# Cross-attention with head mixing, layer norms and capacity-routed expert feed-forward

A Trainium2 kernel in raw Bass, and a series of changes to it. Each change is traced through the code, then its result is given.

The preparation folds the projection and head-mixing weights with the context into `Am` and `Bm`, in 52 bank fills that the tensor engine makes and the scalar and vector engines copy out in turn. A software pipeline over 16 row tiles then computes attention, the residual, the norms and the routing scores `S`; each engine runs its own stages at offsets from a common step `s`, on buffer halves picked by parity. In the routing pipeline the vector engine searches, for each of 8 experts, the threshold that admits 256 tokens not yet taken. Pool gathers those rows, the tensor and scalar engines run the two feed-forward products, and Pool scatters the results. `steps` unrolls the edges of both pipelines and puts the middle in register loops, and semaphores whose counts follow the absolute step index order the engines.

## The inputs

The reference program's inputs, by name, type and shape:

~~~text
x: float32 [2, 1024, 256]
ctx_1024: float32 [2, 64, 256]
L0_xattn_Wq: float32 [256, 16, 64]
L0_xattn_Wk: float32 [256, 16, 64]
L0_xattn_Wv: float32 [256, 16, 64]
L0_xattn_Wth1: float32 [16, 16]
L0_xattn_Wth2: float32 [16, 16]
L0_xattn_Wo: float32 [16, 64, 256]
L0_ffn_centroids: float32 [8, 256]
L0_ffn_ln_g: float32 [256]
L0_ffn_ln_b: float32 [256]
L0_ffn_w1: float32 [8, 256, 1024]
L0_ffn_b1: float32 [8, 1024]
L0_ffn_w2: float32 [8, 1024, 256]
L0_ffn_b2: float32 [8, 256]
~~~

## The kernel

This version passes the check below.

~~~python
import concourse.bass as bass
from concourse import mybir
from contextlib import ExitStack
P = 128
B, Q, C = 2, 1024, 256
K, H, D = 64, 16, 64
T = B * Q // P
CC = C // P
HD = H * D
K8 = 8
KG = K // K8
GROUPS = B * KG
COLS = H * K
E, F = 8, 1024
FC = F // P
CAP = B * Q // E
ST = CAP // P
ROUNDS, BITS = 8, 4
TH = 2 ** BITS - 1
LO = 16
EPS = 1e-5
TAKEN = -3.0e38
C_ID, C_TRI, C_I8, C_IOTA, C_TOK, C_SM, C_EX, C_ONE, C_END = 0, 128, 256, 264, 280, 296, 312, 440, 441
def build(nc, x, ctxT, wqT, wk, wv, wo, wth1, wth2T, centT, gb, w1, b1, w2, b2, consts, iconsts, out):
    f32, bf16, i32 = mybir.dt.float32, mybir.dt.bfloat16, mybir.dt.int32
    ALU, ACT, AX = mybir.AluOpType, mybir.ActivationFunctionType, mybir.AxisListType
    ds = bass.ds
    rows_dram = nc.dram_tensor("rows_scratch", (B * Q, 2 * C), f32, kind="Internal").ap()
    with ExitStack() as top:
        def sb(name, shape, dt=f32, ctx=top):
            return ctx.enter_context(nc.sbuf_tensor(name, shape, dt))
        def sem(name):
            return top.enter_context(nc.semaphore(name))
        bank = [top.enter_context(nc.psum_tensor(f"bank{i}", [P, 512], f32)) for i in range(8)]
        cst = sb("cst", [P, C_END])
        ics = sb("ics", [P, ROUNDS * TH], i32)
        tri_b = sb("tri_b", [P, P], bf16)
        ones_b = sb("ones_b", [P, P], bf16)
        cent = sb("cent", [P, CC, E])
        gbs = sb("gbs", [P, 2, CC])
        b1s = sb("b1s", [P, E * FC])
        b2s = sb("b2s", [P, E, C])
        mhalf = sb("mhalf", [P, T])
        ident = cst[:, C_ID:C_ID + P]
        iota = cst[:, C_IOTA:C_IOTA + LO]
        tok = cst[:, C_TOK:C_TOK + T]
        smask = cst[:, C_SM:C_SM + LO]
        expand = cst[0:LO, C_EX:C_EX + P]
        xs = sb("xs", [P, T, C])
        Am = sb("Am", [P, B, CC, COLS])
        Bm = sb("Bm", [P, GROUPS, C])
        bst = sb("bst", [P, T, 6])
        mv1 = sb("mv1", [P, T, 2])
        r1 = sb("r1", [P, T])
        xn = sb("xn", [P, 2, C])
        xnT = sb("xnT", [P, 2, C])
        pr = sb("pr", [P, 2, COLS])
        mxh = sb("mxh", [P, 2, 2, H])
        mx = sb("mx", [P, 2, H])
        sm = sb("sm", [P, 2, H])
        rs = sb("rs", [P, 2, H])
        pT = sb("pT", [P, 2, COLS])
        x1 = sb("x1", [P, 2, C])
        bst2 = sb("bst2", [P, 2, 6])
        mv2 = sb("mv2", [P, 2, 2])
        sc = sb("sc", [P, 2, 8])
        row = sb("row", [P, 2, 2 * C])
        yTs = sb("yTs", [P, 2, C])
        S = sb("S", [P, E, T])
        M = sb("M", [P, T])
        pen = sb("pen", [P, T])
        cmpb = sb("cmpb", [P, TH, T], bf16)
        cntb = sb("cntb", [P, TH], bf16)
        ok = sb("ok", [P, TH])
        jf = sb("jf", [P, 1])
        shi = sb("shi", [P, 1], i32)
        neg = sb("neg", [P, 1], i32)
        jc = sb("jc", [P, 1])
        bits = sb("bits", [P, 2], i32)
        cand = sb("cand", [P, TH], i32)
        GE = sb("GE", [P, 2 * T], bf16)
        INC = sb("INC", [P, 2 * T], bf16)
        EXC = sb("EXC", [P, 2 * T], bf16)
        one_b = sb("one_b", [P, 2 * T], bf16)
        SEL = sb("SEL", [P, 2 * T])
        SLT = sb("SLT", [P, 2 * T])
        slot = sb("slot", [P, T], i32)
        shl = sb("shl", [P, 2, T], i32)
        Loh = sb("Loh", [P, T, LO])
        Hoh = sb("Hoh", [P, T, LO])
        Htk = sb("Htk", [P, T, LO])
        Rt = sb("Rt", [LO, LO])
        Rx = sb("Rx", [P, LO])
        idf = sb("idf", [P, 2, ST])
        idx = sb("idx", [P, 2, ST], i32)
        with ExitStack() as prep:
            ctx_s = sb("ctx_s", [P, CC, B * K], f32, prep)
            wqT_s = sb("wqT_s", [P, HD // P, C], f32, prep)
            wk_s = sb("wk_s", [P, CC, HD], f32, prep)
            wv_s = sb("wv_s", [P, CC, HD], f32, prep)
            wo_s = sb("wo_s", [P, HD // P, C], f32, prep)
            kvT = sb("kvT", [P, 2, HD // P, B * K], f32, prep)
            AB = sb("AB", [P, CC, GROUPS, H, K8], f32, prep)
            ABT = sb("ABT", [P, 2, GROUPS, C], f32, prep)
            wrep = sb("wrep", [P, 2, H], f32, prep)
            mix = sb("mix", [P, 2, H, K8], f32, prep)
        G = sb("G", [P, 2, ST, 2 * C])
        yT = sb("yT", [P, 2, CC, CAP])
        w1s = sb("w1s", [P, 2, CC, F])
        w2s = sb("w2s", [P, 2, FC, C])
        hT = sb("hT", [P, 2, FC, CAP])
        s_in = {n: sem("in_" + n) for n in ("cst", "ctx", "wk", "wv", "wq", "wo", "rep", "small", "x")}
        s_consts, s_mix = sem("consts_made"), sem("mix_made")
        s_fill, s_evA, s_evD = sem("bank_filled"), sem("filled_copied_act"), sem("filled_copied_dve")
        s_bn1, s_mv1, s_ve1, s_r1 = sem("x_stats"), sem("x_mean_var"), sem("x_var_eps"), sem("x_rstd")
        s_xn, s_xT, s_xTs = sem("xn_made"), sem("xn_transposed"), sem("xnT_copied")
        s_lg, s_mx, s_sub, s_exp = sem("logits_made"), sem("max_made"), sem("max_subtracted"), sem("exp_made")
        s_sum, s_rc, s_pn = sem("sum_made"), sem("recip_made"), sem("probs_made")
        s_pT, s_pTs = sem("probs_transposed"), sem("probsT_copied")
        s_pv, s_x1, s_bn2, s_mv2 = sem("attn_made"), sem("x1_made"), sem("x1_stats"), sem("x1_mean_var")
        s_ln, s_yn, s_res = sem("ln_steps"), sem("yn_made"), sem("residual_made")
        s_row = [sem("row_stored_even"), sem("row_stored_odd")]
        s_yT, s_yTs, s_scp, s_sc = sem("yn_transposed"), sem("ynT_copied"), sem("scores_in_psum"), sem("scores_made")
        r_m, r_cmp, r_cnt, r_tot = sem("masked_scores"), sem("compared"), sem("counted"), sem("totals_made")
        r_j, r_jc, r_v, r_neg, r_bits, r_cand = (sem("r_" + n) for n in ("j", "jc", "shifted", "neg", "bits", "cand"))
        r_ge, r_inc, r_exc, r_rank, r_sel = sem("r_ge"), sem("r_inc"), sem("r_exc"), sem("r_rank"), sem("r_sel")
        r_slt, r_slot, r_hl, r_pen1, r_pen = sem("r_slt"), sem("r_slot"), sem("r_hl"), sem("r_pen1"), sem("r_pen")
        r_oh, r_hoh, r_R, r_Rt, r_Rx, r_Rxm = sem("r_oh"), sem("r_hoh"), sem("r_R"), sem("r_Rt"), sem("r_Rx"), sem("r_Rxm")
        r_idf, r_idx = sem("r_idf"), sem("r_idx")
        e_w1 = [sem("w1_even"), sem("w1_odd")]
        e_w2 = [sem("w2_even"), sem("w2_odd")]
        e_g = [sem(f"gathered{i}") for i in range(4)]
        e_gT, e_yT, e_h, e_hs = sem("rows_transposed"), sem("rowsT_copied"), sem("hidden_in_psum"), sem("hidden_made")
        e_o, e_rb, e_fin = sem("expert_out"), sem("residual_bias"), sem("rows_final")
        e_out = [sem(f"rows_scattered{i}") for i in range(4)]
        block = top.enter_context(nc.Block())
        def wait(eng, s, val):
            if isinstance(val, int) and val <= 0:
                return
            eng.wait_ge(s, val)
        def wait_alone(eng, s, val):
            wait(eng, s, val)
            if not isinstance(val, int):
                eng.nop(nofuse=True)
        def steps(eng, first, loop_from, loop_to, last, step):
            for i in range(first, loop_from):
                step(i, i % 2)
            with eng.Fori(loop_from, loop_to - 1, 2) as i:
                step(i, loop_from % 2)
                step(i + 1, 1 - loop_from % 2)
            for i in range(loop_to, last):
                step(i, i % 2)
        def live(t, n=T):
            return not isinstance(t, int) or 0 <= t < n
        def par(t, u, lag):
            return (u - lag) % 2
        A_FIRST, A_LOOP, A_LOOP_END, A_LAST = -1, 7, 15, T + 4
        R_FIRST, R_LOOP, R_LOOP_END, R_LAST = 0, 3, 7, E + 2
        FILLS = 52
        def wait_copied(eng, f):
            wait(eng, s_evA, f // 2 + 1)
            wait(eng, s_evD, (f + 1) // 2)
        def copy_fill(f, do):
            src = bank[f % 8]
            if f < 2:
                do(kvT[:, 0, 4 * f:4 * f + 4, :], src[:].rearrange("p (j n) -> p j n", j=4), D ** -0.5)
            elif f < 4:
                do(kvT[:, 1, 4 * (f - 2):4 * (f - 2) + 4, :], src[:].rearrange("p (j n) -> p j n", j=4), None)
            elif f < 36:
                side, g = (f - 4) // 16, (f - 4) % 16
                if g < 8:
                    cc, odd, m = g // 4, g % 4 // 2, g % 2
                    dst = AB[:, cc, :, :, :].rearrange("p g (m o) k -> p m o g k", o=2)[:, 4 * m:4 * m + 4, odd, :, :]
                    do(dst, src[:].rearrange("p (m g k) -> p m g k", m=4, g=GROUPS), None)
                else:
                    do(ABT[:, side, 2 * (g - 8):2 * (g - 8) + 2, :], src[:].rearrange("p (g c) -> p g c", g=2), None)
            elif f < 44:
                g = f - 36
                do(Am[:, g // 4, g % 4 // 2, (g % 2) * 512:(g % 2 + 1) * 512], src[:], None)
            else:
                g = f - 44
                do(Bm[:, 2 * g:2 * g + 2, :], src[:].rearrange("p (g c) -> p g c", g=2), None)
        @block.sync
        def _(sp):
            sp.dma_start(cst[:], consts).then_inc(s_in["cst"], 16)
            sp.dma_start(ctx_s[:], ctxT.rearrange("(c p) n -> p c n", p=P)).then_inc(s_in["ctx"], 16)
            sp.dma_start(wk_s[:], wk.rearrange("(c p) n -> p c n", p=P)).then_inc(s_in["wk"], 16)
            sp.dma_start(wqT_s[:], wqT.rearrange("(j p) n -> p j n", p=P)).then_inc(s_in["wq"], 16)
            sp.dma_start(wo_s[:], wo.rearrange("(j p) n -> p j n", p=P)).then_inc(s_in["wo"], 16)
            sp.dma_start(ics[:], iconsts).then_inc(s_in["small"], 16)
            sp.dma_start(cent[:], centT.rearrange("(c p) e -> p c e", p=P)).then_inc(s_in["small"], 16)
            sp.dma_start(gbs[:], gb.rearrange("p (a c) -> p a c", a=2)).then_inc(s_in["small"], 16)
            sp.dma_start(b1s[:], b1).then_inc(s_in["small"], 16)
            sp.dma_start(b2s[:], b2.unsqueeze(0).to_broadcast([P, E, C])).then_inc(s_in["small"], 16)
            sp.wait_ge(s_fill, FILLS)
            wait_copied(sp, FILLS - 1)
            for e in range(2):
                sp.dma_start(w1s[:, e], w1[e].rearrange("(c p) f -> p c f", p=P)).then_inc(e_w1[e], 16)
                sp.dma_start(w2s[:, e], w2[e].rearrange("(c p) f -> p c f", p=P)).then_inc(e_w2[e], 16)
            def store_row(s, u):
                t = s - 5
                if live(t):
                    v = par(t, u, 5)
                    wait(sp, s_yn, t + 1)
                    wait(sp, s_res, t + 1)
                    sp.dma_start(rows_dram[ds(t * P, P), :], row[:, v, :]).then_inc(s_row[v], 16)
            steps(sp, A_FIRST, A_LOOP, A_LOOP_END, A_LAST + 1, store_row)
            def load_w(k, u):
                if live(k, E):
                    v = u
                    wait(sp, e_h, FC // 2 * (k - 1))
                    sp.dma_start(w1s[:, v], w1[ds(k, 1)].rearrange("e (c p) f -> p (e c) f", p=P)).then_inc(e_w1[v], 16)
                    wait(sp, e_o, ST * (k - 1))
                    sp.dma_start(w2s[:, v], w2[ds(k, 1)].rearrange("e (c p) f -> p (e c) f", p=P)).then_inc(e_w2[v], 16)
            steps(sp, 2, 2, 8, 8, load_w)
        @block.gpsimd
        def _(pool):
            for o, src in ((0, wth1), (1, wth2T)):
                for k in range(K8):
                    pool.dma_start(wrep[k:P:K8, o, :], src).then_inc(s_in["rep"], 16)
            nc.gpsimd.memset(mhalf[:], -0.5).then_inc(s_consts, 1)
            nc.gpsimd.memset(pen[:], 0.0).then_inc(s_consts, 1)
            nc.gpsimd.memset(one_b[:], 1.0).then_inc(s_consts, 1)
            nc.gpsimd.memset(ones_b[:], 1.0).then_inc(s_consts, 1)
            pool.wait_ge(s_consts, 4)
            pool.wait_ge(s_ve1, 1)
            nc.gpsimd.tensor_tensor(r1[:], r1[:], mhalf[:], ALU.pow).then_inc(s_r1, 1)
            def attn(s, u):
                t = s - 1
                if live(t):
                    v = par(t, u, 1)
                    wait(pool, s_exp, t + 1)
                    wait_alone(pool, s_rc, t + 1)
                    p4 = pr[:, v, :].rearrange("p (g i k) -> p g i k", g=KG, i=H)
                    pool_mul = nc.gpsimd.tensor_tensor(
                        p4, p4, rs[:, v, :].unsqueeze(1).unsqueeze(3).to_broadcast([P, KG, H, K8]), ALU.mult)
                    pool_mul.then_inc(s_pn, 1)
                t = s - 3
                if live(t):
                    v = par(t, u, 3)
                    c = [sc[:, v, n:n + 1] for n in range(8)]
                    m, var = mv2[:, v, 0:1], mv2[:, v, 1:2]
                    wait(pool, s_mv2, t + 1)
                    wait(pool, s_yn, t - 1)
                    wait_alone(pool, s_res, t - 1)
                    n = 9 * t
                    nc.gpsimd.tensor_scalar(c[0], var, 1.0, EPS, ALU.mult, ALU.add).then_inc(s_ln, 1)
                    wait_alone(pool, s_ln, n + 1)
                    nc.gpsimd.tensor_tensor(c[1], c[0], mhalf[:, 0:1], ALU.pow).then_inc(s_ln, 1)
                    wait_alone(pool, s_ln, n + 2)
                    nc.gpsimd.tensor_scalar(c[2], var, c[1], c[1], ALU.mult, ALU.mult).then_inc(s_ln, 1)
                    wait_alone(pool, s_ln, n + 3)
                    nc.gpsimd.tensor_scalar(c[3], c[2], 1.0, EPS, ALU.mult, ALU.add).then_inc(s_ln, 1)
                    wait_alone(pool, s_ln, n + 4)
                    nc.gpsimd.tensor_tensor(c[4], c[3], mhalf[:, 0:1], ALU.pow).then_inc(s_ln, 1)
                    wait_alone(pool, s_ln, n + 5)
                    nc.gpsimd.tensor_scalar(c[5], c[4], c[1], 1.0, ALU.mult, ALU.mult).then_inc(s_ln, 1)
                    wait_alone(pool, s_ln, n + 6)
                    nc.gpsimd.tensor_scalar(c[6], m, c[5], -1.0, ALU.mult, ALU.mult).then_inc(s_ln, 1)
                    nc.gpsimd.tensor_scalar(c[7], m, c[1], -1.0, ALU.mult, ALU.mult).then_inc(s_ln, 1)
                    nc.gpsimd.tensor_scalar(c[3], c[1], 1.0, 1.0, ALU.mult, ALU.add).then_inc(s_ln, 1)
            steps(pool, A_FIRST, A_LOOP, A_LOOP_END, A_LAST, attn)
            for v in range(2):
                pool.wait_ge(s_row[v], 16 * T // 2)
            pool.wait_ge(s_in["small"], 80)
            def gather(e, v, f):
                wait(pool, r_idx, e + 1)
                for a in range(ST):
                    wait_alone(pool, e_out[2 * v + a], 16 * (e // 2))
                for a in range(ST):
                    pool.indirect_dma_start(
                        out=G[:, v, a, :], out_offset=None, in_=rows_dram,
                        in_offset=bass.IndirectOffsetOnAxis(ap=idx[:, v, a:a + 1], axis=0),
                    ).then_inc(e_g[2 * v + a], 16)
            def bias(e, v, h):
                for a in range(ST):
                    wait_alone(pool, e_g[2 * v + a], 16 * h)
                    nc.gpsimd.tensor_tensor(G[:, v, a, C:], G[:, v, a, C:],
                                            b2s[:, ds(e, 1), :].rearrange("p e c -> p (e c)"), ALU.add).then_inc(e_rb, 1)
            def scatter(e, v):
                for a in range(ST):
                    wait_alone(pool, e_fin, ST * e + a + 1)
                    pool.indirect_dma_start(
                        out=out, out_offset=bass.IndirectOffsetOnAxis(ap=idx[:, v, a:a + 1], axis=0),
                        in_=G[:, v, a, C:], in_offset=None).then_inc(e_out[2 * v + a], 16)
            def experts(k, u):
                if live(k - 2, E):
                    scatter(k - 2, u)
                if live(k - 1, E):
                    v = 1 - u
                    gather(k - 1, v, None)
                    bias(k - 1, v, (k + 1) // 2)
            steps(pool, R_FIRST, R_LOOP, R_LOOP_END, R_LAST, experts)
            for i in range(4):
                pool.wait_ge(e_out[i], 16 * E // 2)
        @block.scalar
        def _(act):
            act.dma_start(wv_s[:], wv.rearrange("(c p) n -> p c n", p=P)).then_inc(s_in["wv"], 16)
            act.dma_start(xs[:], x.rearrange("(t p) c -> p t c", p=P)).then_inc(s_in["x"], 16)
            for f in range(0, FILLS, 2):
                def do(dst, src, scale):
                    nc.scalar.activation(dst, src, ACT.Copy, scale=1.0 if scale is None else scale).then_inc(s_evA, 1)
                act.wait_ge(s_fill, f + 1)
                copy_fill(f, do)
            act.wait_ge(s_in["small"], 80)
            def attn(s, u):
                t = s - 1
                if live(t):
                    v = par(t, u, 1)
                    wait(act, s_sub, 2 * t + 2)
                    nc.scalar.activation(pr[:, v, :], pr[:, v, :], ACT.Exp).then_inc(s_exp, 1)
                t = s + 1
                if live(t):
                    v = par(t, u, -1)
                    wait(act, s_xT, t + 1)
                    wait(act, s_lg, t - 1)
                    nc.scalar.activation(xnT[:, v, :], bank[7][:, 0:C], ACT.Copy).then_inc(s_xTs, 1)
                t = s - 2
                if live(t):
                    v = par(t, u, 2)
                    wait(act, s_pv, t - 1)
                    for g in range(2):
                        wait(act, s_pT, 2 * t + g + 1)
                        nc.scalar.activation(pT[:, v, g * 512:(g + 1) * 512], bank[4 + g][:], ACT.Copy).then_inc(s_pTs, 1)
                t = s - 4
                if live(t):
                    v = par(t, u, 4)
                    wait(act, s_yT, t + 1)
                    wait(act, s_scp, t - 1)
                    for c in range(CC):
                        nc.scalar.activation(yTs[:, v, c * P:(c + 1) * P], bank[7][:, c * P:(c + 1) * P], ACT.Identity,
                                             scale=gbs[:, 0, c:c + 1], bias=gbs[:, 1, c:c + 1]).then_inc(s_yTs, 1)
                t = s - 3
                if live(t):
                    v = par(t, u, 3)
                    wait(act, s_ln, 9 * t + 9)
                    wait(act, s_x1, t + 1)
                    wait(act, s_row[v], 16 * (t // 2))
                    wait(act, s_yT, t - 1)
                    nc.scalar.activation(row[:, v, 0:C], x1[:, v, :], ACT.Identity, scale=sc[:, v, 5:6],
                                         bias=sc[:, v, 6:7]).then_inc(s_yn, 1)
            steps(act, A_FIRST, A_LOOP, A_LOOP_END, A_LAST, attn)
            def rows(e, v):
                wait(act, e_gT, e + 1)
                for c in range(CC):
                    nc.scalar.activation(yT[:, v, c, :], bank[0][:, c * CAP:(c + 1) * CAP], ACT.Identity,
                                         scale=gbs[:, 0, c:c + 1], bias=gbs[:, 1, c:c + 1]).then_inc(e_yT, 1)
            def hidden(e, v, g):
                wait(act, e_h, FC // 2 * e + g + 1)
                for h in range(2):
                    f = 2 * g + h
                    nc.scalar.activation(hT[:, v, f, :], bank[1 + g % 3][:, h * CAP:(h + 1) * CAP], ACT.Gelu_apprx_tanh,
                                         bias=b1s[:, ds(e * FC + f, 1)]).then_inc(e_hs, 1)
            def experts(k, u):
                if live(k - 1, E):
                    v = 1 - u
                    wait(act, e_h, FC // 2 * (k - 2))
                    rows(k - 1, v)
                    wait(act, e_o, ST * (k - 2))
                    for g in range(FC // 2):
                        hidden(k - 1, v, g)
            steps(act, R_FIRST, R_LOOP, R_LOOP_END, R_LAST, experts)
        @block.vector
        def _(dve):
            dve.wait_ge(s_in["cst"], 16)
            dve.wait_ge(s_in["rep"], 16 * 2 * K8)
            for o in range(2):
                nc.vector.tensor_tensor(mix[:, o], wrep[:, o, :].unsqueeze(2).to_broadcast([P, H, K8]),
                                        cst[:, C_I8:C_I8 + K8].unsqueeze(1).to_broadcast([P, H, K8]), ALU.mult).then_inc(s_mix, 1)
            nc.vector.tensor_copy(tri_b[:], cst[:, C_TRI:C_TRI + P]).then_inc(s_mix, 1)
            def do(dst, src, scale):
                nc.vector.tensor_copy(dst, src).then_inc(s_evD, 1) if scale is None else \
                    nc.vector.tensor_scalar(dst, src, scale, None, ALU.mult).then_inc(s_evD, 1)
            for f in range(1, FILLS, 2):
                dve.wait_ge(s_fill, f + 1)
                copy_fill(f, do)
                if f == 3:
                    dve.wait_ge(s_in["x"], 16)
                    for t in range(T):
                        nc.vector.bn_stats(bst[:, t, :], xs[:, t, :]).then_inc(s_bn1, 1)
                    for t in range(T):
                        dve.wait_ge(s_bn1, t + 1)
                        nc.vector.bn_aggr(mv1[:, t, :], bst[:, t, :]).then_inc(s_mv1, 1)
                    dve.wait_ge(s_mv1, T)
                    nc.vector.tensor_scalar(r1[:], mv1[:, :, 1], EPS, None, ALU.add).then_inc(s_ve1, 1)
            dve.wait_ge(s_r1, 1)
            def attn(s, u):
                t = s + 1
                if live(t):
                    v = par(t, u, -1)
                    wait(dve, s_xT, t - 1)
                    nc.vector.tensor_scalar(xn[:, v, :], xs[:, ds(t, 1), :].rearrange("p t c -> p (t c)"),
                                            mv1[:, ds(t, 1), 0], r1[:, ds(t, 1)],
                                            ALU.subtract, ALU.mult).then_inc(s_xn, 1)
                t = s - 1
                if live(t):
                    v = par(t, u, 1)
                    wait(dve, s_exp, t + 1)
                    nc.vector.tensor_reduce(sm[:, v, :], pr[:, v, :].rearrange("p (g i k) -> p i g k", g=KG, i=H),
                                            AX.XY, ALU.add).then_inc(s_sum, 1)
                    wait(dve, s_sum, t + 1)
                    wait(dve, s_pn, t - 1)
                    nc.vector.reciprocal(rs[:, v, :], sm[:, v, :]).then_inc(s_rc, 1)
                t = s - 3
                if live(t):
                    v = par(t, u, 3)
                    wait(dve, s_pv, t + 1)
                    wait(dve, s_yn, t - 1)
                    wait(dve, s_res, t - 1)
                    nc.vector.tensor_tensor(x1[:, v, :], bank[6][:, 0:C],
                                            xs[:, ds(t, 1), :].rearrange("p t c -> p (t c)"), ALU.add).then_inc(s_x1, 1)
                    wait(dve, s_x1, t + 1)
                    nc.vector.bn_stats(bst2[:, v, :], x1[:, v, :]).then_inc(s_bn2, 1)
                    wait(dve, s_bn2, t + 1)
                    wait_alone(dve, s_ln, 9 * (t - 1))
                    nc.vector.bn_aggr(mv2[:, v, :], bst2[:, v, :]).then_inc(s_mv2, 1)
                t = s - 4
                if live(t):
                    v = par(t, u, 4)
                    wait(dve, s_ln, 9 * t + 9)
                    wait(dve, s_row[v], 16 * (t // 2))
                    nc.vector.tensor_scalar(row[:, v, C:], x1[:, v, :], sc[:, v, 3:4], sc[:, v, 7:8],
                                            ALU.mult, ALU.add).then_inc(s_res, 1)
                t = s
                if live(t):
                    v = par(t, u, 0)
                    lg = [bank[2 * v][:], bank[2 * v + 1][:]]
                    wait(dve, s_lg, t + 1)
                    for g in range(2):
                        nc.vector.tensor_reduce(mxh[:, v, g, :], lg[g].rearrange("p (g i k) -> p i g k", i=H, k=K8),
                                                AX.XY, ALU.max).then_inc(s_mx, 1)
                    wait(dve, s_mx, 3 * t + 2)
                    nc.vector.tensor_tensor(mx[:, v, :], mxh[:, v, 0, :], mxh[:, v, 1, :], ALU.max).then_inc(s_mx, 1)
                    wait(dve, s_mx, 3 * t + 3)
                    wait(dve, s_pT, 2 * (t - 1))
                    for g in range(2):
                        nc.vector.tensor_tensor(
                            pr[:, v, g * 512:(g + 1) * 512].rearrange("p (g i k) -> p g i k", i=H, k=K8),
                            lg[g].rearrange("p (g i k) -> p g i k", i=H, k=K8),
                            mx[:, v, :].unsqueeze(1).unsqueeze(3).to_broadcast([P, KG // 2, H, K8]),
                            ALU.subtract).then_inc(s_sub, 1)
                t = s - 4
                if live(t):
                    wait(dve, s_scp, t + 1)
                    nc.vector.tensor_copy(S[:, :, ds(t, 1)].rearrange("p e t -> p (e t)"),
                                          bank[7][:, C:C + E]).then_inc(s_sc, 1)
            steps(dve, A_FIRST, A_LOOP, A_LOOP_END, A_LAST, attn)
            dve.wait_ge(s_sc, T)
            dve.wait_ge(s_consts, 4)
            nc.vector.tensor_copy(M[:], S[:, 0, :]).then_inc(r_m, 1)
            def search(k, r):
                n = ROUNDS * k + r
                thr = (ics[:, 0:TH] if r == 0 else cand[:]).bitcast(f32)
                wait(dve, r_m, k + 1)
                if r > 0:
                    wait(dve, r_cand, (ROUNDS - 1) * k + r)
                nc.vector.tensor_tensor(cmpb[:], M[:].unsqueeze(1).to_broadcast([P, TH, T]),
                                        thr.unsqueeze(2).to_broadcast([P, TH, T]), ALU.is_ge).then_inc(r_cmp, 1)
                wait(dve, r_cmp, n + 1)
                wait(dve, r_tot, n)
                with nc.allow_low_precision(reason="counts of at most 16 are exact in bfloat16"):
                    nc.vector.tensor_reduce(cntb[:], cmpb[:], AX.X, ALU.add).then_inc(r_cnt, 1)
                wait(dve, r_tot, n + 1)
                nc.vector.tensor_scalar(ok[:], bank[6][:, 0:TH], float(CAP), 0.0, ALU.is_ge, ALU.add,
                                        accum_out=jf[:]).then_inc(r_j, 1)
                wait(dve, r_j, n + 1)
                a, b = (r + 1) % 2, r % 2
                if r == 0:
                    nc.vector.tensor_scalar(neg[:], jf[:], 8.0, -1.0, ALU.is_lt, ALU.mult).then_inc(r_neg, 1)
                    nc.vector.tensor_scalar(jc[:], jf[:], 8.0, -8.0, ALU.is_ge, ALU.mult).then_inc(r_jc, 1)
                    wait(dve, r_jc, k + 1)
                    nc.vector.tensor_scalar(shi[:], jf[:], jc[:], 2.0 ** 28, ALU.add, ALU.mult).then_inc(r_v, 1)
                    wait(dve, r_neg, k + 1)
                    wait(dve, r_v, n + 1)
                    nc.vector.tensor_tensor(bits[:, b:b + 1], shi[:], neg[:], ALU.bitwise_xor).then_inc(r_bits, 1)
                    wait(dve, r_bits, n + 1)
                    nc.vector.tensor_scalar(cand[:], ics[:, TH:2 * TH], bits[:, b:b + 1], None,
                                            ALU.bitwise_xor).then_inc(r_cand, 1)
                else:
                    nc.vector.tensor_scalar(shi[:], jf[:], 2.0 ** (32 - BITS * (r + 1)), None, ALU.mult).then_inc(r_v, 1)
                    wait(dve, r_v, n + 1)
                    if r < ROUNDS - 1:
                        nc.vector.tensor_scalar(cand[:], ics[:, (r + 1) * TH:(r + 2) * TH], bits[:, a:a + 1], shi[:],
                                                ALU.bitwise_xor, ALU.bitwise_xor).then_inc(r_cand, 1)
                    nc.vector.tensor_tensor(bits[:, b:b + 1], bits[:, a:a + 1], shi[:], ALU.bitwise_xor).then_inc(r_bits, 1)
            def select(k):
                th = bits[:, (ROUNDS - 1) % 2:(ROUNDS - 1) % 2 + 1].bitcast(f32)
                wait(dve, r_bits, ROUNDS * (k + 1))
                wait(dve, r_rank, k)
                nc.vector.tensor_scalar(GE[:, 0:T], M[:], th, None, ALU.is_gt).then_inc(r_ge, 1)
                nc.vector.tensor_scalar(GE[:, T:], M[:], th, None, ALU.is_equal).then_inc(r_ge, 1)
                wait(dve, r_ge, 2 * k + 2)
                nc.vector.tensor_tensor_scan(INC[:], one_b[:], GE[:], 0.0, ALU.mult, ALU.add).then_inc(r_inc, 1)
                wait(dve, r_inc, k + 1)
                nc.vector.tensor_tensor(EXC[:], INC[:], GE[:], ALU.subtract).then_inc(r_exc, 1)
                rank = bank[6][:, 32:32 + 2 * T]
                wait(dve, r_rank, k + 1)
                nc.vector.scalar_tensor_tensor(SEL[:], rank, float(CAP), GE[:], ALU.is_lt, ALU.mult).then_inc(r_sel, 1)
                wait(dve, r_sel, k + 1)
                nc.vector.scalar_tensor_tensor(SLT[:], rank, 1.0, SEL[:], ALU.add, ALU.mult).then_inc(r_slt, 1)
                nc.vector.scalar_tensor_tensor(pen[:], SEL[:, 0:T], TAKEN, pen[:], ALU.mult, ALU.add).then_inc(r_pen1, 1)
                wait(dve, r_pen1, k + 1)
                nc.vector.scalar_tensor_tensor(pen[:], SEL[:, T:], TAKEN, pen[:], ALU.mult, ALU.add).then_inc(r_pen, 1)
            def next_scores(k):
                wait(dve, r_pen, k)
                nc.vector.tensor_tensor(M[:], S[:, ds(k, 1), :].rearrange("p e t -> p (e t)"), pen[:], ALU.add).then_inc(r_m, 1)
            def tokens(k, v):
                wait(dve, r_slt, k + 1)
                nc.vector.scalar_tensor_tensor(slot[:], SLT[:, 0:T], -1.0, SLT[:, T:], ALU.add, ALU.add).then_inc(r_slot, 1)
                wait(dve, r_slot, k + 1)
                nc.vector.tensor_scalar(shl[:, 0, :], slot[:], 15, None, ALU.bitwise_and).then_inc(r_hl, 1)
                nc.vector.tensor_scalar(shl[:, 1, :], slot[:], 4, None, ALU.arith_shift_right).then_inc(r_hl, 1)
                wait(dve, r_hl, 2 * k + 2)
                wait(dve, r_R, k)
                io = iota.unsqueeze(1).to_broadcast([P, T, LO])
                nc.vector.tensor_tensor(Loh[:], io, shl[:, 0, :].unsqueeze(2).to_broadcast([P, T, LO]), ALU.is_equal).then_inc(r_oh, 1)
                nc.vector.tensor_tensor(Hoh[:], io, shl[:, 1, :].unsqueeze(2).to_broadcast([P, T, LO]), ALU.is_equal).then_inc(r_hoh, 1)
                wait(dve, r_hoh, k + 1)
                nc.vector.tensor_tensor(Htk[:], Hoh[:], tok.unsqueeze(2).to_broadcast([P, T, LO]), ALU.mult).then_inc(r_oh, 1)
                wait(dve, r_R, k + 1)
                nc.vector.tensor_copy(Rt[:], bank[7][0:LO, 0:LO]).then_inc(r_Rt, 1)
                wait(dve, r_Rx, k + 1)
                nc.vector.tensor_tensor(Rx[:], bank[7][:, 32:32 + LO], smask, ALU.mult).then_inc(r_Rxm, 1)
                wait(dve, r_Rxm, k + 1)
                nc.vector.tensor_reduce(idf[:, v, :], Rx[:].rearrange("p (a b) -> p a b", a=ST), AX.X, ALU.add).then_inc(r_idf, 1)
                wait(dve, r_idf, k + 1)
                for a in range(ST):
                    wait(dve, e_out[2 * v + a], 16 * (k // 2))
                nc.vector.tensor_copy(idx[:, v, :], idf[:, v, :]).then_inc(r_idx, 1)
            def final(e, v):
                for a in range(ST):
                    wait(dve, e_o, ST * e + a + 1)
                    wait(dve, e_rb, ST * e + a + 1)
                    nc.vector.tensor_tensor(G[:, v, a, C:], bank[4 + a][:, 0:C], G[:, v, a, C:], ALU.add).then_inc(e_fin, 1)
            def experts(k, u):
                if live(k, E) and not (isinstance(k, int) and k == 0):
                    next_scores(k)
                for r in range(ROUNDS):
                    if live(k, E):
                        search(k, r)
                    if r == ROUNDS // 2 - 1 and live(k - 2, E):
                        final(k - 2, u)
                if live(k, E):
                    select(k)
                    tokens(k, u)
            steps(dve, R_FIRST, R_LOOP, R_LOOP_END, R_LAST, experts)
        @block.tensor
        def _(pe):
            def mm(out_, l, r, start, stop):
                return nc.tensor.matmul(out_, l, r, start=start, stop=stop)
            pe.wait_ge(s_in["ctx"], 16)
            f = 0
            for side, (w, name) in enumerate(((wk_s, "wk"), (wv_s, "wv"))):
                pe.wait_ge(s_in[name], 16)
                for g in range(2):
                    for j in range(4):
                        for c in range(CC):
                            last = mm(bank[f][:, j * P:(j + 1) * P], w[:, c, (4 * g + j) * P:(4 * g + j + 1) * P],
                                      ctx_s[:, c, :], c == 0, c == CC - 1)
                    last.then_inc(s_fill, 1)
                    f += 1
            for side, (w, name) in enumerate(((wqT_s, "wq"), (wo_s, "wo"))):
                pe.wait_ge(s_in[name], 16)
                wait_copied(pe, 1 + 2 * side)
                for c in range(CC):
                    if f >= 8:
                        wait_copied(pe, f - 8 + 3)
                    for h in range(H):
                        m, o = h // 2, h % 2
                        q = slice(o * D, (o + 1) * D)
                        last = mm(bank[(f + 2 * o + m // 4) % 8][:, m % 4 * P:(m % 4 + 1) * P],
                                  w[q, m, c * P:(c + 1) * P], kvT[q, side, m, :], True, True)
                    last.then_inc(s_fill, 4)
                    f += 4
                wait_copied(pe, f - 1)
                for g in range(8):
                    wait_copied(pe, f - 8)
                    for h in range(2):
                        for c in range(CC):
                            last = nc.tensor.transpose(bank[f % 8][:, h * C + c * P:h * C + (c + 1) * P],
                                                       AB[:, c, 2 * g + h, :, :].rearrange("p h k -> p (h k)"), ident)
                    last.then_inc(s_fill, 1)
                    f += 1
            pe.wait_ge(s_mix, 3)
            for side in range(2):
                for g in range(8):
                    wait_copied(pe, f - 8)
                    if g == 0 and side == 0:
                        wait_copied(pe, f - 1)
                    if side == 0:
                        for j in range(4):
                            k, c = g // 4 * KG + g % 2 * 4 + j, g % 4 // 2
                            last = mm(bank[f % 8][:, j * P:(j + 1) * P], ABT[:, 0, k, c * P:(c + 1) * P],
                                      mix[:, 0].rearrange("p h k -> p (h k)"), True, True)
                    else:
                        for j in range(2):
                            last = mm(bank[f % 8][:, j * C:(j + 1) * C], mix[:, 1].rearrange("p h k -> p (h k)"),
                                      ABT[:, 1, 2 * g + j, :], True, True)
                    last.then_inc(s_fill, 1)
                    f += 1
            assert f == FILLS
            wait_copied(pe, FILLS - 1)
            pe.wait_ge(s_in["small"], 80)
            def attn(s, u):
                t = s + 1
                if live(t):
                    v = par(t, u, -1)
                    wait(pe, s_xn, t + 1)
                    wait(pe, s_xTs, t)
                    wait(pe, s_sc, s - 4)
                    for c in range(CC):
                        last = nc.tensor.transpose(bank[7][:, c * P:(c + 1) * P], xn[:, v, c * P:(c + 1) * P], ident)
                    last.then_inc(s_xT, 1)
                t = s - 2
                if live(t):
                    v = par(t, u, 2)
                    wait(pe, s_pn, t + 1)
                    for g in range(2):
                        wait(pe, s_pTs, 2 * (t - 1) + g + 1)
                        for j in range(4):
                            q = (4 * g + j) * P
                            last = nc.tensor.transpose(bank[4 + g][:, j * P:(j + 1) * P], pr[:, v, q:q + P], ident)
                        last.then_inc(s_pT, 1)
                t = s - 4
                if live(t):
                    v = par(t, u, 4)
                    wait(pe, s_yn, t + 1)
                    if live(s + 1):
                        wait(pe, s_xTs, s + 2)
                    else:
                        wait(pe, s_sc, t)
                    for c in range(CC):
                        last = nc.tensor.transpose(bank[7][:, c * P:(c + 1) * P], row[:, v, c * P:(c + 1) * P], ident)
                    last.then_inc(s_yT, 1)
                t = s
                if live(t):
                    v = par(t, u, 0)
                    wait(pe, s_xTs, t + 1)
                    wait(pe, s_sub, 2 * (t - 1))
                    for g in range(2):
                        for c in range(CC):
                            last = mm(bank[2 * v + g][:], xnT[:, v, c * P:(c + 1) * P],
                                      Am[:, ds(t // (T // B), 1), c, g * 512:(g + 1) * 512].rearrange("p b n -> p (b n)"),
                                      c == 0, c == CC - 1)
                    last.then_inc(s_lg, 1)
                t = s - 4
                if live(t):
                    v = par(t, u, 4)
                    wait(pe, s_yTs, 2 * t + 2)
                    for c in range(CC):
                        last = mm(bank[7][:, C:C + E], yTs[:, v, c * P:(c + 1) * P], cent[:, c, :], c == 0, c == CC - 1)
                    last.then_inc(s_scp, 1)
                t = s - 2
                if live(t):
                    v = par(t, u, 2)
                    wait(pe, s_x1, t)
                    for g in range(KG):
                        wait(pe, s_pTs, 2 * t + g // 4 + 1)
                        last = mm(bank[6][:, 0:C], pT[:, v, g * P:(g + 1) * P],
                                  Bm[:, ds(t // (T // B) * KG + g, 1), :].rearrange("p g c -> p (g c)"), g == 0, g == KG - 1)
                    last.then_inc(s_pv, 1)
            steps(pe, A_FIRST, A_LOOP, A_LOOP_END, A_LAST, attn)
            pe.wait_ge(s_sc, T)
            def total(k, r):
                n = ROUNDS * k + r
                wait(pe, r_cnt, n + 1)
                wait(pe, r_j, n)
                if r == 0:
                    wait(pe, r_slt, k)
                mm(bank[6][:, 0:TH], ones_b[:], cntb[:], True, True).then_inc(r_tot, 1)
            def ranks(k):
                wait(pe, r_exc, k + 1)
                wait(pe, r_j, ROUNDS * (k + 1))
                mm(bank[6][:, 32:32 + 2 * T], tri_b[:], GE[:], True, False)
                mm(bank[6][:, 32:32 + 2 * T], ones_b[:], EXC[:], False, True).then_inc(r_rank, 1)
            def tokens(k):
                wait(pe, r_oh, 2 * k + 2)
                wait(pe, r_Rxm, k)
                for t in range(T):
                    last = mm(bank[7][0:LO, 0:LO], Loh[:, t, :], Htk[:, t, :], t == 0, t == T - 1)
                last.then_inc(r_R, 1)
                wait(pe, r_Rt, k + 1)
                mm(bank[7][:, 32:32 + LO], expand, Rt[:], True, True).then_inc(r_Rx, 1)
            def rows(e, v, h):
                wait(pe, e_yT, 2 * e)
                for a in range(ST):
                    wait(pe, e_g[2 * v + a], 16 * h)
                    for c in range(CC):
                        last = nc.tensor.transpose(bank[0][:, c * CAP + a * P:c * CAP + (a + 1) * P],
                                                   G[:, v, a, c * P:(c + 1) * P], ident)
                last.then_inc(e_gT, 1)
            def up(e, v, g, h):
                if g == 0:
                    wait(pe, e_w1[v], 16 * h)
                    wait(pe, e_yT, 2 * e + 2)
                b = g % 3
                if g == 3:
                    wait(pe, e_hs, FC * e + 2)
                else:
                    wait(pe, e_hs, FC * (e - 1) + (8 if g == 0 else 2 * g + 2))
                for q in range(2):
                    f = 2 * g + q
                    for c in range(CC):
                        last = mm(bank[1 + b][:, q * CAP:(q + 1) * CAP], w1s[:, v, c, f * P:(f + 1) * P],
                                  yT[:, v, c, :], c == 0, c == CC - 1)
                last.then_inc(e_h, 1)
            def down(e, v, a, q, h):
                if q == 0:
                    wait(pe, e_w2[v], 16 * h)
                    wait(pe, e_fin, ST * e)
                for f in range(q * FC // 2, (q + 1) * FC // 2):
                    if a == 0:
                        wait(pe, e_hs, FC * e + f + 1)
                    last = mm(bank[4 + a][:, 0:C], hT[:, v, f, a * P:(a + 1) * P], w2s[:, v, f, :], f == 0, f == FC - 1)
                if q == 1:
                    last.then_inc(e_o, 1)
            def experts(k, u):
                for r in range(ROUNDS // 2):
                    if live(k, E):
                        total(k, r)
                    if live(k - 2, E):
                        down(k - 2, u, r // 2, r % 2, k // 2)
                if live(k - 1, E):
                    rows(k - 1, 1 - u, (k + 1) // 2)
                for r in range(ROUNDS // 2, ROUNDS):
                    if live(k, E):
                        total(k, r)
                    if live(k - 1, E):
                        up(k - 1, 1 - u, r - ROUNDS // 2, (k + 1) // 2)
                if live(k, E):
                    ranks(k)
                    tokens(k)
            steps(pe, R_FIRST, R_LOOP, R_LOOP_END, R_LAST, experts)
_NAMES = ["x", "ctxT", "wqT", "wk", "wv", "wo", "wth1", "wth2T", "centT", "gb", "w1", "b1", "w2", "b2", "consts", "iconsts"]
def kernel(**inputs):
    import numpy as np
    import concourse.bacc as bacc
    from concourse import mybir as mb
    from concourse.bass_utils import run_bass_kernel_spmd as run
    a = {k: np.asarray(v) for k, v in inputs.items()}
    g, b = a["L0_ffn_ln_g"], a["L0_ffn_ln_b"]
    consts = np.zeros((P, C_END), np.float32)
    p = np.arange(P)
    consts[:, C_ID:C_ID + P] = p[:, None] == p
    consts[:, C_TRI:C_TRI + P] = p[:, None] < p
    consts[:, C_I8:C_I8 + K8] = p[:, None] % K8 == np.arange(K8)
    consts[:, C_IOTA:C_IOTA + LO] = np.arange(LO)
    consts[:, C_TOK:C_TOK + T] = np.arange(T) * P + p[:, None]
    consts[:, C_SM:C_SM + LO] = np.arange(LO) % 8 == p[:, None] // LO
    consts[:LO, C_EX:C_EX + P] = np.arange(LO)[:, None] == p % LO
    ic = np.zeros((ROUNDS, TH), np.int64)
    for r in range(ROUNDS):
        ic[r] = np.arange(1, TH + 1) << (32 - BITS * (r + 1))
    ic[0] = np.where(ic[0] >= 2 ** 31, ic[0] ^ 2 ** 31, ic[0] ^ (2 ** 32 - 1))
    iconsts = np.ascontiguousarray(np.broadcast_to(ic.reshape(1, -1), (P, ROUNDS * TH))).astype(np.uint32).view(np.int32)
    arrays = {
        "x": a["x"].reshape(B * Q, C),
        "ctxT": a["ctx_1024"].reshape(B * K, C).T,
        "wqT": a["L0_xattn_Wq"].transpose(1, 2, 0).reshape(HD, C),
        "wk": a["L0_xattn_Wk"].reshape(C, HD),
        "wv": a["L0_xattn_Wv"].reshape(C, HD),
        "wo": a["L0_xattn_Wo"].reshape(HD, C),
        "wth1": a["L0_xattn_Wth1"],
        "wth2T": a["L0_xattn_Wth2"].T,
        "centT": a["L0_ffn_centroids"].T,
        "gb": np.stack([g.reshape(CC, P).T, b.reshape(CC, P).T], 1).reshape(P, 2 * CC),
        "w1": a["L0_ffn_w1"],
        "b1": a["L0_ffn_b1"].reshape(E * FC, P).T,
        "w2": a["L0_ffn_w2"],
        "b2": a["L0_ffn_b2"],
        "consts": consts,
        "iconsts": iconsts,
    }
    arrays = {k + "_dram": np.ascontiguousarray(v) for k, v in arrays.items()}
    nc = bacc.Bacc("TRN2", target_bir_lowering=False, num_devices=1)
    args = [nc.dram_tensor(n + "_dram", arrays[n + "_dram"].shape, mb.dt.from_np(arrays[n + "_dram"].dtype),
                           kind="ExternalInput").ap() for n in _NAMES]
    out = nc.dram_tensor("out_dram", (B * Q, C), mb.dt.float32, kind="ExternalOutput").ap()
    build(nc, *args, out)
    r = run(nc, [arrays], core_ids=[0])
    return r.results[0]["out_dram"].reshape(B, Q, C)
~~~

## The check

Each version is built for the chip and then run in the instruction-level simulator with its race detector on. The run must end, and the outputs must be finite and agree with the reference within bounds. A version can fail by a data race (a PSUM bank conflict among them), a semaphore race, a deadlock, NaN or inf, wrong values, a read of memory that it has not written, or a refusal by the build. The simulator fills memory that was never written with NaN and refuses most reads of bytes that still belong to an earlier tile.

## Change 1, to the kernel above

~~~diff
--- before.py
+++ after.py
@@ -154,8 +154,8 @@
             return not isinstance(t, int) or 0 <= t < n
         def par(t, u, lag):
             return (u - lag) % 2
-        A_FIRST, A_LOOP, A_LOOP_END, A_LAST = -1, 7, 15, T + 4
-        R_FIRST, R_LOOP, R_LOOP_END, R_LAST = 0, 3, 7, E + 2
+        A_FIRST, A_LOOP, A_LOOP_END, A_LAST = -1, 5, 15, T + 4
+        R_FIRST, R_LOOP, R_LOOP_END, R_LAST = 0, 2, 8, E + 2
         FILLS = 52
         def wait_copied(eng, f):
             wait(eng, s_evA, f // 2 + 1)
@@ -542,8 +542,16 @@
                         final(k - 2, u)
                 if live(k, E):
                     select(k)
+                    if not isinstance(k, int) or k < E - 1:
+                        next_scores(k + 1)
                     tokens(k, u)
-            steps(dve, R_FIRST, R_LOOP, R_LOOP_END, R_LAST, experts)
+            for k in range(0, 2):
+                experts(k, k % 2)
+            with dve.Fori(2, 5, 2) as k:
+                experts(k, 0)
+                experts(k + 1, 1)
+            for k in range(6, R_LAST):
+                experts(k, k % 2)
         @block.tensor
         def _(pe):
             def mm(out_, l, r, start, stop):
~~~

The change moves the bounds of the `A_` and `R_` loops, gives the vector engine its own loop over `experts`, and adds `next_scores(k + 1)` after `select(k)` while keeping `next_scores(k)` at the head. Two things are to be checked: whether `search`'s wait on `r_m` for `k + 1` covers the latest write of `M`, and whether `select(k)` has finished reading `M` before `next_scores(k + 1)` overwrites it.

The `tensor_copy` before the routing loop writes `M` and brings `r_m` to 1. In `experts(0, 0)` the head call is skipped; after `select(0)`, `next_scores(1)` rewrites `M` and makes `r_m` 2. `experts(1, 1)` opens with `next_scores(1)` again: `r_pen` already stands at 1, so `M` is written once more, and only that write's completion makes `r_m` 3.

The first `search` of expert 1 then executes `wait(dve, r_m, k + 1)`, a wait for 2, which the earlier write meets alone. Its `ALU.is_ge` compare reads `M` with nothing ordering it after the newest write. The Trainium skill's VectorE page says queue order does not make a same-engine read-after-write safe. `S` and `pen` are unchanged between the two writes, so at this read a chip would see the same bytes; the detector judges order.

`select(k)` reads `M` in two compares, each adding 1 to `r_ge`. `wait(dve, r_ge, 2 * k + 2)` stands ahead of the scan and of `next_scores(k + 1)`, so that place holds. The read of `M` in expert 1's search is a data race.

Verdict: it fails with a data race.

Result: the version failed with a data race.

~~~text
RaceCondition: Single-core race (core 0)
READ(M) without proper synchronization with prior op WRITE(M) which is DVE instruction #340, but this READ is only synchronized with DVE instructions through #338.
Prior Instruction I-1602 : DVE TensorTensor wait:S[r_pen]>=1 out=[dt.float32@M_set:[[16, 128], [1, 16]]] in=[dt.float32@S_set+16:[[128, 128], [1, 16]], dt.float32@pen_set:[[16, 128], [1, 16]]] op=AluOpType.add  update:S[masked_scores]++1
Current Instruction I-1604 : DVE TensorTensor wait:S[masked_scores]>=2 out=[dt.bfloat16@cmpb_set:[[240, 128], [1, 240]]] in=[dt.float32@M_set:[[16, 128], [0, 15], [1, 16]], dt.float32@ics_set:[[120, 128], [1, 15], [0, 16]]] op=AluOpType.is_ge  update:S[compared]++1
~~~

## Change 2, to the kernel above

~~~diff
--- before.py
+++ after.py
@@ -154,8 +154,8 @@
             return not isinstance(t, int) or 0 <= t < n
         def par(t, u, lag):
             return (u - lag) % 2
-        A_FIRST, A_LOOP, A_LOOP_END, A_LAST = -1, 7, 15, T + 4
-        R_FIRST, R_LOOP, R_LOOP_END, R_LAST = 0, 3, 7, E + 2
+        A_FIRST, A_LOOP, A_LOOP_END, A_LAST = -1, 5, 15, T + 4
+        R_FIRST, R_LOOP, R_LOOP_END, R_LAST = 0, 2, 8, E + 2
         FILLS = 52
         def wait_copied(eng, f):
             wait(eng, s_evA, f // 2 + 1)
~~~

The change starts the `A_` register loop at 5 instead of 7 and widens the `R_` register loop from 3–7 to 2–8, leaving fewer unrolled steps. Two things are to be checked: whether every stage that `live` admits for a register index is in range from `s` = 5 to 14 and `k` = 2 to 7, and whether buffer halves and semaphore counts still match at the new loop edges.

`Fori(loop_from, loop_to - 1, 2)` with bounds 5 and 15 takes 5, 7, 9, 11 and 13, and each trip makes steps `i` and `i + 1`, so `s` covers 5 to 14. Row `s + 1` is then 6 to 15, `s - 1` 4 to 13, `s - 2` 3 to 12, `s - 3` 2 to 11, `s - 4` 1 to 10 and `s - 5` 0 to 9, all inside 16. The routing loop takes 2, 4 and 6: `k` is 2 to 7, `k - 1` 1 to 6 and `k - 2` 0 to 5, all inside 8. Every stage admitted unchecked has a real row or expert.

Unrolled steps pass `i % 2`; the loops pass 1 for odd `s` starting at 5, and 0 for even `k` starting at 2, which is the same parity. Waits count absolute indices. At `s` = 5, `x1` for row 2 reuses half 0 after `s_yn` and `s_res` reach 1, which row 0 supplies. At the exit, `k` = 8 gathers expert 7 into half 1 after `e_out[2]` and `e_out[3]` reach 48, the scatters of experts 1, 3 and 5. Both edges match.

Verdict: it passes the check.

Result: the version passed the check.

## Change 3, on top of change 2

~~~diff
--- before.py
+++ after.py
@@ -533,8 +533,6 @@
                     wait(dve, e_rb, ST * e + a + 1)
                     nc.vector.tensor_tensor(G[:, v, a, C:], bank[4 + a][:, 0:C], G[:, v, a, C:], ALU.add).then_inc(e_fin, 1)
             def experts(k, u):
-                if live(k, E) and not (isinstance(k, int) and k == 0):
-                    next_scores(k)
                 for r in range(ROUNDS):
                     if live(k, E):
                         search(k, r)
@@ -542,8 +540,16 @@
                         final(k - 2, u)
                 if live(k, E):
                     select(k)
+                    if not isinstance(k, int) or k < E - 1:
+                        next_scores(k + 1)
                     tokens(k, u)
-            steps(dve, R_FIRST, R_LOOP, R_LOOP_END, R_LAST, experts)
+            for k in range(0, 2):
+                experts(k, k % 2)
+            with dve.Fori(2, 5, 2) as k:
+                experts(k, 0)
+                experts(k + 1, 1)
+            for k in range(6, R_LAST):
+                experts(k, k % 2)
         @block.tensor
         def _(pe):
             def mm(out_, l, r, start, stop):
~~~

The change moves the `next_scores` call from the head of `experts` to just after `select`, for expert `k + 1`, and writes out the vector engine's loop over `experts` by hand. Two things are to be checked: whether `M` is rewritten only after `select(k)` has read it and `pen` is complete, and whether the new loop runs each expert once, with one `r_m` increment before each `search`.

`select(k)` reads `M` in its `ALU.is_gt` and `ALU.is_equal` instructions, which each add 1 to `r_ge`, and `wait(dve, r_ge, 2 * k + 2)` precedes the scan. The compares of `search` finished earlier, under `wait(dve, r_cmp, n + 1)`. `next_scores(k + 1)` comes later on the same queue and waits for `r_pen` at `k + 1`, the count that the second `pen` update of expert `k` gives. So `M` is overwritten after its last read, from a complete `pen`. `tokens(k)` touches neither buffer, and the next `pen` write follows `search(k + 1, 0)`, whose wait on `r_m` covers this read of `pen`.

The hand-written loop makes steps 0 and 1, then `dve.Fori(2, 5, 2)` takes 2 and 4 for steps 2 to 5, then 6 to 9: ten steps, each once, with parity `k % 2`. The initial copy makes `r_m` 1. Steps 0 to 6 each add one, the register steps unconditionally and step 6 because 6 < 7; step 7 adds none. Before `search(k, 0)` the count reaches exactly `k + 1`, up to 8.

Verdict: it passes the check.

Result: the version passed the check.
